# Transformer layer with rotary grouped-query attention and a ternary-weight gated feed-forward

A Trainium2 kernel in raw Bass, and a series of changes to it. Each change is traced through the code, then its result is given.

The kernel normalises `x`, projects it on the PE, rotates queries and keys on the DVE, and splits them into three bf16 parts that pass through DRAM into `QC` and `KA`. Attention then runs over `NB` = 64 blocks of eight steps: the PE writes scores to `PS[:, 0:4, :]`, the ACT takes exponentials into `PF`, Pool and DVE form the remainder `PR`, and the PE accumulates products with `VP` in banks 6 and 7. Tiles for the row maximum of later blocks alternate between banks 4 and 5, and the maxima return through `MT` in bank 4 as four extra rows of `QC`. After the blocks, `turn`, `context_half` and `project` form the output projection, and a second normalisation feeds the `up` and `down` matmuls with ternary weights. Each engine runs its own program, and counted semaphores order the shared buffers.

## The inputs

The reference program's inputs, by name, type and shape:

~~~text
L0_attn_x: float32 [1, 2048, 256]
L0_attn_W_attn: float32 [256, 576]
L0_attn_W_out: float32 [1024, 256]
L0_attn_b_out: float32 [256]
L0_ffn_w1: float32 [704, 256]
L0_ffn_w2: float32 [704, 256]
L0_ffn_w3: float32 [256, 704]
~~~

## The kernel

This version passes the check below.

~~~python
import concourse.bass as bass
from concourse import mybir
from contextlib import ExitStack
import numpy as np
fp32 = mybir.dt.float32
bf16 = mybir.dt.bfloat16
fp16 = mybir.dt.float16
u32 = mybir.dt.uint32
ALU = mybir.AluOpType
ACT = mybir.ActivationFunctionType
AX = mybir.AxisListType
L, D = 2048, 256
NH, NKV, DK, DV = 16, 4, 16, 64
HF = DK // 2
FF = 704
P = 128
NT = L // P
NC = L // 512
DC = D // P
NB = NH * NC
STEPS = NT // 2
KROWS = 6 * DK
MROW = KROWS
QROWS = KROWS + 4
SHIFT = 8.3125
VW = 130
POOLW = 704
FCH = [(i * P, min(P, FF - i * P)) for i in range((FF + P - 1) // P)]
OC = NH * DV // P
PRW = 129
NR = NC * 3
PSLOTS = 6
TERMS = [(0, 0), (0, 1), (1, 0), (1, 1), (0, 2), (2, 0)]
def layer(nc, x, w_qkv, w_out, b_out, w1t, w2t, w3t, cos_t, sin_t, ksin_t, ident, out):
    q_parts = nc.dram_tensor("q_parts", (3, 2, P, L), bf16, kind="Internal").ap()
    k_parts = nc.dram_tensor("k_parts", (3, 2, NKV * HF, L), bf16, kind="Internal").ap()
    ctx = ExitStack()
    with ctx:
        def sb(name, shape, dt):
            return ctx.enter_context(nc.sbuf_tensor(name, shape, dt))
        def sem(name):
            return ctx.enter_context(nc.semaphore(name))
        QC = sb("QC", [P, NB, 512], bf16)
        KA = sb("KA", [P, NKV * L], bf16)
        VP = sb("VP", [P, NT, NKV, VW], fp16)
        PF = sb("PF", [P, 4, 1024], fp32)
        PR = sb("PR", [P, 4, 1024], fp16)
        MX = sb("MX", [P, 4, 4], fp32)
        NM = sb("NM", [P, 4], fp32)
        R1 = sb("R1", [P, 4], fp32)
        MP = sb("MP", [P, 4, 4], bf16)
        EV = sb("EV", [P, 4, 129], fp32)
        CS = sb("CS", [P, 4, DV], fp32)
        RR = sb("RR", [P, 4], fp32)
        XS = sb("XS", [P, NT, D], fp32)
        WO = sb("WO", [P, OC, D], fp32)
        WT = sb("WT", [P, 2 * DC * FF + len(FCH) * D], fp16)
        W1Q = WT[:, 0:DC * FF].rearrange("p (c n) -> p c n", c=DC)
        W2Q = WT[:, DC * FF:2 * DC * FF].rearrange("p (c n) -> p c n", c=DC)
        W3Q = WT[:, 2 * DC * FF:].rearrange("p (c n) -> p c n", c=len(FCH))
        PT = sb("PT", [P, PSLOTS, 3, 512], bf16)
        XNT = sb("XNT", [P, DC, L], fp32)
        ID = sb("ID", [P, P], fp32)
        IDB = sb("IDB", [P, P], bf16)
        ONES = sb("ONES", [P, P], fp32)
        BO = sb("BO", [P, D], fp32)
        ST = sb("ST", [P, NT, 6], fp32)
        MV = sb("MV", [P, NT, 2], fp32)
        RS = sb("RS", [P, 6, NT], fp32)
        WS = sb("WS", [P, 16], fp32)
        SC = sb("SC", [P, 8], fp32)
        QCF = QC[:, :, :].rearrange("p b n -> p (b n)").bitcast(fp32)
        XN = PF[:, :, :].rearrange("p a b -> p (a b)").rearrange("p (t n) -> p t n", t=NT)
        VF = PF[:, :, :].rearrange("p a b -> p (a b)")
        COS = WO[:, :, :].rearrange("p c n -> p (c n)")
        SIN = WT[:, 0:2 * L].bitcast(fp32)
        KSIN = QCF[:, 8192:10240]
        RT = QCF[:, 10240:15360].rearrange("p (s n) -> p s n", n=512)
        WQ = PR[:, :, :].rearrange("p a b -> p (a b)").bitcast(fp32)[:, 0:1280].rearrange("p (c n) -> p c n", c=DC)
        QF = QC[:, :, :].rearrange("p b n -> p (b n)").bitcast(fp32).rearrange("p (b i e) -> p b i e", b=NB, i=4)
        CT = KA[:, :].bitcast(fp32).rearrange("p (r i c t) -> p r i c t", r=2, i=2, c=OC)
        X2 = PF[:, :, :].rearrange("p a b -> p (a b)").rearrange("p (t n) -> p t n", t=NT)
        T2H = PR[:, :, :].rearrange("p a b -> p (a b)").rearrange("p (c t) -> p c t", c=DC)
        T2L = XNT[:, 0, :].bitcast(fp16).rearrange("p (c t) -> p c t", c=DC)
        HP = QCF[:, 0:6144].bitcast(fp16).rearrange("p (r q f t) -> p r q f t", r=2, q=2, f=len(FCH))
        SG = QCF[:, 8192:9216].rearrange("p (r t) -> p r t", r=2)
        HD = QCF[:, 9216:11264].rearrange("p (r t) -> p r t", r=4)
        PHI = PF[:, :, :].rearrange("p a b -> p (a b)").bitcast(bf16)\
            .rearrange("p (a b two) -> p a b two", a=4, two=2)[:, :, :, 1]
        PTF = PT[:, :, :, :].rearrange("p a b c -> p (a b c)").bitcast(fp32)
        RW1, RW2, RW3 = PTF[:, 0:DC * FF], PTF[:, DC * FF:2 * DC * FF], \
            PTF[:, 2 * DC * FF:2 * DC * FF + len(FCH) * D]
        PS = ctx.enter_context(nc.psum_tensor("PS", [P, 8, 512], fp32))
        SCO = PS[:, 0:4, :]
        ACC = PS[:, 6:8, :].rearrange("p b (i n) -> p (b i) n", i=2)
        MT = PS[:, 4, :].bitcast(bf16)
        xin = [sem(f"xin{j}") for j in range(NC)]
        (wq_in, tab_in, id_in, bo_in, wo_in) = map(sem, ("wq_in", "tab_in", "id_in", "bo_in", "wo_in"))
        rw_in = [sem(f"rw_in{i}") for i in range(3)]
        (ones_set, idb_set, cst_set) = map(sem, ("ones_set", "idb_set", "cst_set"))
        dch = sem("dch")
        (std_a, xn_ready, tr_ready, xnt_a, rw_zero) = map(sem, ("std_a", "xn_ready", "tr_ready", "xnt_a", "rw_zero"))
        (k_ready, q_ready, v_ready, v_sb, roped, hi_a, rem_p, mid_a, low_p) = map(sem, (
            "k_ready", "q_ready", "v_ready", "v_sb", "roped", "hi_a", "rem_p", "mid_a", "low_p"))
        parts_out = [sem(f"parts_out{i}") for i in range(PSLOTS)]
        q_in = [sem(f"q_in{j}") for j in range(NC + 1)]
        (k_in, k_ones, amax_d, aall_p, vscale, v_hi, vp_ready) = map(sem, (
            "k_in", "k_ones", "amax_d", "aall_p", "vscale", "v_hi", "vp_ready"))
        (wabs, wsum, wgam, w_tern) = map(sem, ("wabs", "wsum", "wgam", "w_tern"))
        s_ready = sem("s_ready")
        e_done = sem("e_done")
        x_ready = sem("x_ready")
        x_read = sem("x_read")
        nm_d = sem("nm_d")
        mt_ready = sem("mt_ready")
        m_rows = sem("m_rows")
        r_pool = sem("r_pool")
        r_dve = sem("r_dve")
        pv_done = sem("pv_done")
        evac = sem("evac")
        rr_d = sem("rr_d")
        cs_p = sem("cs_p")
        norm_d = sem("norm_d")
        (var_d, bo_p) = map(sem, ("var_d", "bo_p"))
        (ct_ready, ct_a, ct_d, y_ready, y_read, t2_ready, t2_hi, t2_lo) = map(sem, (
            "ct_ready", "ct_a", "ct_d", "y_ready", "y_read", "t2_ready", "t2_hi", "t2_lo"))
        (x2_ready, std2_a, g_ready, sig_a, hid_d, hh_a, hl_d, o_ready, o_sb, o_out) = map(sem, (
            "x2_ready", "std2_a", "g_ready", "sig_a", "hid_d", "hh_a", "hl_d", "o_ready", "o_sb", "o_out"))
        block = ctx.enter_context(nc.Block())
        def kv_of(b):
            return b // (NB // NKV)
        def max_tiles(s):
            return [(1 if s < 2 else 2, (2 * s + 12) % 16 + n) for n in range(2)]
        def rotated(i):
            return (None, i, 64) if i < NC else ((i - NC) % 2, (i - NC) // 2, P)
        def sent(i):
            before = [16 * (2 if n < NC else 1) for n in range(i % PSLOTS, i + 1, PSLOTS)]
            return parts_out[i % PSLOTS], sum(before)
        def context_half(eng, copy, done, m, i, hp):
            eng.wait_ge(ct_ready, m + 1)
            if m >= 2 and hp == 0:
                eng.wait_ge(y_ready, 2 * (m - 1))
            copy(CT[64 * hp:64 * hp + 64, m % 2, i, :, :].rearrange("p (b c) t -> p b (c t)", b=2),
                 PS[64 * i:64 * i + 64, 2 * hp:2 * hp + 2, :]).then_inc(done, 1)
        @block.sync
        def _(sp):
            for j in range(NC):
                sp.dma_start(XS[:, 4 * j:4 * j + 4, :],
                             x[j * 512:(j + 1) * 512, :].rearrange("(t p) d -> p t d", p=P)).then_inc(xin[j], 16)
                if j == 0:
                    sp.dma_start(ID[:], ident).then_inc(id_in, 16)
                    sp.dma_start(WQ, w_qkv.rearrange("(c p) n -> p c n", p=P)).then_inc(wq_in, 16)
            sp.dma_start(COS, cos_t).then_inc(tab_in, 16)
            sp.dma_start(KSIN[64:128, :], ksin_t).then_inc(tab_in, 16)
            sp.dma_start(SIN, sin_t).then_inc(tab_in, 16)
            sp.dma_start(BO[:], b_out.partition_broadcast(P)).then_inc(bo_in, 16)
            def send(i):
                half, j, _ = rotated(i)
                tok = slice(j * 512, (j + 1) * 512)
                sp.wait_ge(low_p, i + 1)
                if half is None:
                    for h in range(2):
                        sp.dma_start(k_parts[:, h, :, tok].rearrange("q r n -> r q n"),
                                     PT[32 * h:32 * h + 32, i % PSLOTS, :, :]).then_inc(parts_out[i % PSLOTS], 16)
                else:
                    sp.dma_start(q_parts[:, half, :, tok].rearrange("q r n -> r q n"),
                                 PT[:, i % PSLOTS, :, :]).then_inc(parts_out[i % PSLOTS], 16)
            def rows_of(g, h):
                return slice(2 * HF * g + HF * h, 2 * HF * g + HF * h + HF)
            for i in range(NC):
                send(i)
            for i in range(NC):
                sp.wait_ge(*sent(i))
            for g, (_, kp) in enumerate(TERMS):
                for h in range(2):
                    sp.dma_start(KA[rows_of(g, h), :].rearrange("f (k t) -> f k t", k=NKV),
                                 k_parts[kp, h, :, :].rearrange("(k f) t -> f k t", f=HF)).then_inc(k_in, 16)
            heads = NH // 2
            for j in range(NC):
                for i in (NC + 2 * j, NC + 2 * j + 1):
                    send(i)
                for i in (NC + 2 * j, NC + 2 * j + 1):
                    sp.wait_ge(*sent(i))
                for g, (qp, _) in enumerate(TERMS):
                    for h in range(2):
                        sp.dma_start(QC[rows_of(g, h), j:heads * NC:NC, :],
                                     q_parts[qp, h, 0:heads * HF, j * 512:(j + 1) * 512]
                                     .rearrange("(a f) t -> f a t", f=HF)).then_inc(q_in[j], 16)
            for g, (qp, _) in enumerate(TERMS):
                for h in range(2):
                    sp.dma_start(QC[rows_of(g, h), heads * NC:, :].rearrange("f (a b) n -> f a (b n)", a=heads),
                                 q_parts[qp, h, heads * HF:, :].rearrange("(a f) t -> f a t", f=HF)).then_inc(q_in[NC], 16)
            sp.dma_start(WO[:, :, :], w_out.rearrange("(c p) n -> p c n", p=P)).then_inc(wo_in, 16)
            sp.dma_start(RW1.rearrange("p (c n) -> p c n", c=DC),
                         w1t.rearrange("(c p) n -> p c n", p=P)).then_inc(rw_in[0], 16)
            sp.dma_start(RW2.rearrange("p (c n) -> p c n", c=DC),
                         w2t.rearrange("(c p) n -> p c n", p=P)).then_inc(rw_in[1], 16)
            nf = FF // P
            sp.dma_start(RW3[:, 0:nf * D].rearrange("p (c n) -> p c n", c=nf),
                         w3t[0:nf * P, :].rearrange("(c p) n -> p c n", p=P)).then_inc(rw_in[2], 16)
            sp.dma_start(RW3[0:FF - nf * P, nf * D:], w3t[nf * P:, :]).then_inc(rw_in[2], 16)
            for n in range(NT):
                sp.wait_ge(o_sb, n + 1)
                sp.dma_start(out[n * P:(n + 1) * P, :], XS[:, n, :]).then_inc(o_out, 16)
            sp.wait_ge(o_out, 16 * NT)
        @block.gpsimd
        def _(pool):
            nc.gpsimd.memset(KA[MROW:MROW + 4, :], 1.0).then_inc(k_ones, 1)
            pool.wait_ge(k_ones, 1)
            nc.gpsimd.memset(ONES[:], 1.0).then_inc(ones_set, 1)
            nc.gpsimd.memset(VP[:, :, :, DV:DV + 1], 1.0).then_inc(cst_set, 1)
            nc.gpsimd.memset(MP[:, :, 3:4], SHIFT).then_inc(cst_set, 1)
            pool.wait_ge(cst_set, 2)
            def remainder(i):
                _, _, rows = rotated(i)
                pool.wait_ge(hi_a, i + 1)
                if i >= 3:
                    pool.wait_ge(low_p, i - 2)
                nc.gpsimd.tensor_tensor(RT[0:rows, 7 + i % 3, :], RT[0:rows, 4 + i % 3, :],
                                        PT[0:rows, i % PSLOTS, 0, :], ALU.subtract).then_inc(rem_p, 1)
            def low(i):
                _, _, rows = rotated(i)
                pool.wait_ge(mid_a, i + 1)
                nc.gpsimd.tensor_tensor(PT[0:rows, i % PSLOTS, 2, :], RT[0:rows, 7 + i % 3, :],
                                        PT[0:rows, i % PSLOTS, 1, :], ALU.subtract).then_inc(low_p, 1)
            for i in range(NR + 1):
                if i < NR:
                    remainder(i)
                if i >= 1:
                    low(i - 1)
                if i == NC:
                    pool.wait_ge(amax_d, 1)
                    nc.gpsimd.partition_all_reduce(SC[:, 1:2], SC[:, 0:1], P,
                                                   bass.bass_isa.ReduceOp.max).then_inc(aall_p, 1)
            for i in range(NR - PSLOTS, NR):
                pool.wait_ge(*sent(i))
            nc.gpsimd.memset(RW3[64:128, (FF // P) * D:], 0.0).then_inc(rw_zero, 1)
            pool.wait_ge(rw_zero, 1)
            def pool_block(b, first=False):
                for s in range(STEPS):
                    t = 8 * b + s
                    pool.wait_ge(e_done, t + 1)
                    if not (first and s < 4):
                        pool.wait_ge(pv_done, t - 3)
                    nc.gpsimd.tensor_tensor(PR[:, s % 4, 0:POOLW], PF[:, s % 4, 0:POOLW], PHI[:, s % 4, 0:POOLW],
                                            ALU.subtract).then_inc(r_pool, 1)
                    if s == 3 and not first:
                        add_parts(b - 1)
            def add_parts(b):
                pool.wait_ge(evac, b + 1)
                nc.gpsimd.tensor_tensor(CS[:, :, :], EV[:, :, 0:DV], EV[:, :, DV + 1:129], ALU.add).then_inc(cs_p, 1)
            pool_block(0, first=True)
            with pool.Fori(1, NB - 2) as b:
                pool_block(b)
            pool_block(NB - 2)
            pool_block(NB - 1)
            add_parts(NB - 1)
            pool.wait_ge(bo_in, 16)
            for n in range(NT):
                nc.gpsimd.tensor_tensor(XS[:, n, :], XS[:, n, :], BO[:, :], ALU.add).then_inc(bo_p, 1)
        @block.scalar
        def _(act):
            def hi(i):
                _, _, rows = rotated(i)
                act.wait_ge(roped, i + 1)
                if i >= PSLOTS:
                    act.wait_ge(*sent(i - PSLOTS))
                nc.scalar.copy(PT[0:rows, i % PSLOTS, 0, :], RT[0:rows, 4 + i % 3, :]).then_inc(hi_a, 1)
            def mid(i):
                _, _, rows = rotated(i)
                act.wait_ge(rem_p, i + 1)
                nc.scalar.copy(PT[0:rows, i % PSLOTS, 1, :], RT[0:rows, 7 + i % 3, :]).then_inc(mid_a, 1)
            def v_out(n):
                act.wait_ge(v_ready, n + 1)
                nc.scalar.copy(VF[:, n * 512:(n + 1) * 512], PS[:, 6 + n % 2, :]).then_inc(v_sb, 1)
            def v_high():
                act.wait_ge(vscale, 1)
                nc.scalar.activation(VP[:, :, :, 0:DV].rearrange("p t k e -> p (t k) e"),
                                     VF.rearrange("p (a e) -> p a e", e=DV), ACT.Copy, scale=SC[:, 5:6]).then_inc(v_hi, 1)
            def square_root(j, done):
                act.wait_ge(var_d, len(sqrts) + 1)
                nc.scalar.activation(RS[:, 1, 4 * j:4 * j + 4], RS[:, 0, 4 * j:4 * j + 4], ACT.Sqrt).then_inc(done, 1)
                sqrts.append(j)
            sqrts = []
            for j in range(NC):
                square_root(j, std_a)
                act.wait_ge(tr_ready, j + 1)
                for c in range(DC):
                    nc.scalar.copy(XNT[:, c, j * 512:(j + 1) * 512], PS[:, 2 * (j % 2) + c, :]).then_inc(xnt_a, 1)
                if j >= 1:
                    hi(j - 1)
                if j >= 2:
                    mid(j - 2)
            for n in range(2):
                v_out(n)
            hi(NC - 1)
            mid(NC - 2)
            for n in range(2, 2 * NC):
                v_out(n)
                if n == 3:
                    mid(NC - 1)
            for i in range(NC, NR):
                hi(i)
                mid(i)
                if i == NC + 1:
                    v_high()
            def take_out(b):
                act.wait_ge(pv_done, 8 * b + 8)
                nc.scalar.copy(EV[:, :, :], ACC[:, :, 0:129]).then_inc(evac, 1)
            def max_rows(b):
                act.wait_ge(mt_ready, b + 1)
                nc.scalar.copy(QC[MROW:MROW + 4, bass.ds(b, 1), :].rearrange("p o n -> p (o n)"),
                               MT[MROW:MROW + 4, 0:512]).then_inc(m_rows, 1)
            def act_block(b, first=False, ahead=2):
                for s in range(STEPS):
                    t = 8 * b + s
                    act.wait_ge(s_ready, t + 1)
                    if not (first and s < 4):
                        act.wait_ge(pv_done, t - 3)
                    nc.scalar.activation(PF[:, s % 4, :].rearrange("p (k n) -> p k n", k=2),
                                         SCO[:, 2 * (s % 2):2 * (s % 2) + 2, :], ACT.Exp).then_inc(e_done, 1)
                    if s == 1 and not first:
                        take_out(b - 1)
                    if s == 6 and ahead >= 1:
                        max_rows(b + 1)
            max_rows(0)
            act.wait_ge(vp_ready, 1)
            act_block(0, first=True)
            with act.Fori(1, NB - 2) as b:
                act_block(b)
            act_block(NB - 2, ahead=1)
            act_block(NB - 1, ahead=0)
            take_out(NB - 1)
            w_abs = (W1Q, W2Q, W3Q)
            def norm_high(j):
                for c in range(DC):
                    act.wait_ge(t2_ready, 2 * j + c + 1)
                    nc.scalar.copy(T2H[:, c, j * 512:(j + 1) * 512], PS[:, 6 + c, :]).then_inc(t2_hi, 1)
            for m in range(NT // 2):
                for hp in range(2):
                    context_half(act, nc.scalar.copy, ct_a, m, 0, hp)
                if m < 3:
                    act.wait_ge(rw_in[m], 16 if m < 2 else 32)
                    if m == 2:
                        act.wait_ge(rw_zero, 1)
                    nc.scalar.activation(w_abs[m].rearrange("p c n -> p (c n)").bitcast(bf16), (RW1, RW2, RW3)[m],
                                         ACT.Abs, accum_out=WS[:, m:m + 1]).then_inc(wabs, 1)
                if m % 2 == 0 and m >= 2:
                    square_root(m // 2 - 1, std2_a)
                if m % 2 == 1 and m >= 3:
                    norm_high(m // 2 - 1)
            square_root(NC - 1, std2_a)
            norm_high(NC - 1)
            def hidden_hi(i):
                j, f = divmod(i, len(FCH))
                act.wait_ge(hid_d, i + 1)
                if j >= 2:
                    act.wait_ge(o_ready, 4 * (j - 1))
                rows = FCH[f][1]
                nc.scalar.copy(HP[0:rows, j % 2, 0, f, :], HD[0:rows, i % 4, :]).then_inc(hh_a, 1)
            NG = NC * len(FCH)
            for i in range(NG + 1):
                if i < NG:
                    rows = FCH[i % len(FCH)][1]
                    act.wait_ge(g_ready, i + 1)
                    if i >= 2:
                        act.wait_ge(hid_d, i - 1)
                    nc.scalar.activation(SG[0:rows, i % 2, :], PS[0:rows, 2 * (i % 3), :],
                                         ACT.Sigmoid).then_inc(sig_a, 1)
                if i >= 1:
                    hidden_hi(i - 1)
        @block.vector
        def _(dve):
            count = [0]
            def step(ins):
                ins.then_inc(dch, 1)
                count[0] += 1
                return count[0]
            def need(n):
                dve.wait_ge(dch, n)
            def rstd(j, std, n):
                r = [RS[:, k, 4 * j:4 * j + 4] for k in range(6)]
                nc.vector.tensor_scalar(r[0], MV[:, 4 * j:4 * j + 4, 1], 1e-5, None, ALU.add).then_inc(var_d, 1)
                dve.wait_ge(var_d, n)
                dve.wait_ge(std, j + 1)
                need(step(nc.vector.reciprocal(r[2], r[1])))
                need(step(nc.vector.tensor_tensor(r[3], r[2], r[2], ALU.mult)))
                need(step(nc.vector.tensor_tensor(r[4], r[3], r[0], ALU.mult)))
                need(step(nc.vector.tensor_scalar(r[3], r[4], -0.5, 1.5, ALU.mult, ALU.add)))
                need(step(nc.vector.tensor_tensor(r[5], r[2], r[3], ALU.mult)))
            def normalised(j, to, done):
                for n in range(4 * j, 4 * j + 4):
                    nc.vector.tensor_scalar(to[:, n, :], XS[:, n, :], MV[:, n, 0:1], RS[:, 5, n:n + 1],
                                            ALU.subtract, ALU.mult).then_inc(done, 1)
            def layer_norm(j):
                dve.wait_ge(xin[j], 16)
                for n in range(4 * j, 4 * j + 4):
                    at = step(nc.vector.bn_stats(ST[:, n, :], XS[:, n, :]))
                for n in range(4 * j, 4 * j + 4):
                    need(at - 3 + n - 4 * j)
                    last = step(nc.vector.bn_aggr(MV[:, n, :], ST[:, n, :]))
                need(last)
                rstd(j, std_a, j + 1)
                normalised(j, XN, xn_ready)
            def rope(i):
                half, j, rows = rotated(i)
                tok = slice(j * 512, (j + 1) * 512)
                p1, p2 = 2 * (i % 2), 2 * (i % 2) + 1
                if i >= 2:
                    dve.wait_ge(roped, i - 1)
                if i >= 3:
                    dve.wait_ge(hi_a, i - 2)
                    dve.wait_ge(rem_p, i - 2)
                if half is None:
                    dve.wait_ge(k_ready, j + 1)
                    kp = PS[:, 4 + j % 2, :]
                    step(nc.vector.tensor_tensor(RT[0:64, p1, :], kp[0:64, :], COS[0:64, tok], ALU.mult))
                    need(step(nc.vector.tensor_tensor(RT[0:64, p2, :], kp[64:128, :], KSIN[64:128, tok], ALU.mult)))
                else:
                    dve.wait_ge(q_ready, j + 1)
                    qa, qb = PS[:, 2 * half + j % 2, :], PS[:, 2 * (1 - half) + j % 2, :]
                    step(nc.vector.tensor_tensor(RT[:, p1, :], qa, COS[:, tok], ALU.mult))
                    need(step(nc.vector.tensor_tensor(RT[:, p2, :], qb, SIN[:, tok], ALU.mult)))
                nc.vector.tensor_tensor(RT[0:rows, 4 + i % 3, :], RT[0:rows, p1, :], RT[0:rows, p2, :],
                                        ALU.subtract if half == 0 else ALU.add).then_inc(roped, 1)
            layer_norm(0)
            dve.wait_ge(id_in, 16)
            nc.vector.tensor_copy(IDB[:], ID[:]).then_inc(idb_set, 1)
            dve.wait_ge(tab_in, 48)
            for j in range(1, NC):
                layer_norm(j)
                rope(j - 1)
            rope(NC - 1)
            dve.wait_ge(v_sb, 8)
            nc.vector.tensor_reduce(SC[:, 0:1], VF, AX.X, ALU.max, apply_absolute_value=True).then_inc(amax_d, 1)
            rope(NC)
            rope(NC + 1)
            dve.wait_ge(aall_p, 1)
            need(step(nc.vector.tensor_scalar(SC[:, 2:3].bitcast(u32), SC[:, 1:2].bitcast(u32), 0x7f800000, None,
                                              ALU.bitwise_and)))
            need(step(nc.vector.tensor_scalar(SC[:, 3:4], SC[:, 2:3], 2.0 ** -100, 2.0 ** 126, ALU.max, ALU.min)))
            need(step(nc.vector.reciprocal(SC[:, 4:5], SC[:, 3:4])))
            step(nc.vector.tensor_scalar(SC[:, 6:7], SC[:, 3:4], 2.0 ** -13, None, ALU.mult))
            nc.vector.tensor_scalar(SC[:, 5:6], SC[:, 4:5], 2.0 ** 13, None, ALU.mult).then_inc(vscale, 1)
            for i in range(NC + 2, NR):
                rope(i)
                if i == NC + 4:
                    dve.wait_ge(v_hi, 1)
                    dve.wait_ge(vscale, 1)
                    nc.vector.scalar_tensor_tensor(
                        out=VP[:, :, :, DV + 1:VW - 1].rearrange("p t k e -> p (t k) e"),
                        in0=VF.rearrange("p (a e) -> p a e", e=DV), scalar=SC[:, 5:6],
                        in1=VP[:, :, :, 0:DV].rearrange("p t k e -> p (t k) e"),
                        op0=ALU.mult, op1=ALU.subtract).then_inc(vp_ready, 1)
            def maximum(b, u):
                dve.wait_ge(x_ready, 16 * b + u + 1)
                if u == 0 and not (isinstance(b, int) and b == 0):
                    dve.wait_ge(nm_d, 5 * b - 4)
                nc.vector.tensor_reduce(MX[:, u // 4, u % 4:u % 4 + 1], PS[:, 4 + u % 2, :], AX.X,
                                        ALU.max).then_inc(x_read, 1)
            def split_max(b, k):
                if k == 0:
                    dve.wait_ge(x_read, 16 * b + 16)
                    ins = nc.vector.tensor_reduce(NM[:, :], MX[:, :, :], AX.X, ALU.max, negate=True)
                else:
                    dve.wait_ge(nm_d, 5 * b + k)
                    ins = (None,
                           lambda: nc.vector.tensor_copy(MP[:, :, 0], NM[:, :]),
                           lambda: nc.vector.tensor_tensor(R1[:, :], NM[:, :], MP[:, :, 0], ALU.subtract),
                           lambda: nc.vector.tensor_copy(MP[:, :, 1], R1[:, :]),
                           lambda: nc.vector.tensor_tensor(MP[:, :, 2], R1[:, :], MP[:, :, 1], ALU.subtract))[k]()
                ins.then_inc(nm_d, 1)
            def normalise(b, k):
                if k == 0:
                    dve.wait_ge(evac, b + 1)
                    nc.vector.reciprocal(RR[:, :], EV[:, :, DV]).then_inc(rr_d, 1)
                else:
                    dve.wait_ge(rr_d, b + 1)
                    dve.wait_ge(cs_p, b + 1)
                    rr = RR[:, :].rearrange("p (i o) -> p i o", o=1).to_broadcast([P, 4, DV])
                    nc.vector.scalar_tensor_tensor(
                        out=QF[:, bass.ds(b, 1), :, :].rearrange("p o i e -> p (o i) e"), in0=CS[:, :, :],
                        scalar=SC[:, 6:7], in1=rr, op0=ALU.mult, op1=ALU.mult).then_inc(norm_d, 1)
            def dve_block(b, first=False, ahead=2):
                for s in range(STEPS):
                    t = 8 * b + s
                    dve.wait_ge(e_done, t + 1)
                    if not (first and s < 4):
                        dve.wait_ge(pv_done, t - 3)
                    nc.vector.tensor_tensor(PR[:, s % 4, POOLW:], PF[:, s % 4, POOLW:], PHI[:, s % 4, POOLW:],
                                            ALU.subtract).then_inc(r_dve, 1)
                    for n, (d, u) in enumerate(max_tiles(s)):
                        if d <= ahead:
                            maximum(b + d, u)
                        if ahead >= 1 and (s, n) in ((1, 1), (2, 0), (2, 1), (3, 0), (3, 1)):
                            split_max(b + 1, 2 * s + n - 3)
                    if not first and s in (4, 6):
                        normalise(b - 1, s // 2 - 2)
            for u in range(16):
                maximum(0, u)
            for k in range(5):
                split_max(0, k)
            for u in range(12):
                maximum(1, u)
            dve_block(0, first=True)
            with dve.Fori(1, NB - 2) as b:
                dve_block(b)
            dve_block(NB - 2, ahead=1)
            dve_block(NB - 1, ahead=0)
            for k in range(2):
                normalise(NB - 1, k)
            def ternary(i):
                raw, q = ((RW1, W1Q), (RW2, W2Q), (RW3, W3Q))[i]
                need(step(nc.vector.tensor_scalar(raw, raw, WS[:, 12 + i:13 + i], -1.0, ALU.mult, ALU.max)))
                need(step(nc.vector.tensor_scalar(raw, raw, 1.0, 12582912.0, ALU.min, ALU.add)))
                nc.vector.tensor_scalar(q.rearrange("p c n -> p (c n)"), raw, -12582912.0, None,
                                        ALU.add).then_inc(w_tern, 1)
            def norm_low(j):
                for c in range(DC):
                    dve.wait_ge(t2_hi, 2 * j + c + 1)
                    tok = slice(j * 512, (j + 1) * 512)
                    nc.vector.tensor_tensor(T2L[:, c, tok], PS[:, 6 + c, :], T2H[:, c, tok],
                                            ALU.subtract).then_inc(t2_lo, 1)
            for hp in range(2):
                context_half(dve, nc.vector.tensor_copy, ct_d, 0, 1, hp)
            for n in range(NT):
                if n == 8:
                    dve.wait_ge(wsum, 1)
                    need(step(nc.vector.tensor_scalar(WS[:, 8:11], PS[:, 4, 256:259], 1.0 / (D * FF), 1e-8,
                                                      ALU.mult, ALU.add)))
                    nc.vector.reciprocal(WS[:, 12:15], WS[:, 8:11]).then_inc(wgam, 1)
                    dve.wait_ge(wgam, 1)
                if n % 2 == 0 and n < NT - 2:
                    for hp in range(2):
                        context_half(dve, nc.vector.tensor_copy, ct_d, n // 2 + 1, 1, hp)
                dve.wait_ge(y_ready, n + 1)
                dve.wait_ge(bo_p, n + 1)
                need(step(nc.vector.tensor_tensor(XS[:, n, :], XS[:, n, :], PS[:, 4 + n % 2, 0:D], ALU.add)))
                need(step(nc.vector.bn_stats(ST[:, n, :], XS[:, n, :])))
                nc.vector.bn_aggr(MV[:, n, :], ST[:, n, :]).then_inc(y_read, 1)
                if n % 4 == 3:
                    dve.wait_ge(y_read, n + 1)
                    rstd(n // 4, std2_a, NC + n // 4 + 1)
                    normalised(n // 4, X2, x2_ready)
                if n % 4 == 1 and n >= 5:
                    norm_low(n // 4 - 1)
                if n in (10, 12, 14):
                    ternary(n // 2 - 5)
            norm_low(NC - 1)
            NG = NC * len(FCH)
            def hidden_lo(i):
                j, f = divmod(i, len(FCH))
                rows = FCH[f][1]
                dve.wait_ge(hh_a, i + 1)
                nc.vector.tensor_tensor(HP[0:rows, j % 2, 1, f, :], HD[0:rows, i % 4, :], HP[0:rows, j % 2, 0, f, :],
                                        ALU.subtract).then_inc(hl_d, 1)
            def results(j):
                for i in range(4):
                    n = 4 * j + i
                    dve.wait_ge(o_ready, n + 1)
                    nc.vector.tensor_tensor(XS[:, n, :], XS[:, n, :], PS[:, 6 + n % 2, 0:D], ALU.add).then_inc(o_sb, 1)
            for i in range(NG):
                rows = FCH[i % len(FCH)][1]
                dve.wait_ge(sig_a, i + 1)
                if i >= 4:
                    dve.wait_ge(hl_d, i - 3)
                nc.vector.tensor_tensor(HD[0:rows, i % 4, :], SG[0:rows, i % 2, :], PS[0:rows, 2 * (i % 3) + 1, :],
                                        ALU.mult).then_inc(hid_d, 1)
                if i >= 1:
                    hidden_lo(i - 1)
                if i % len(FCH) == len(FCH) - 1 and i >= len(FCH):
                    results(i // len(FCH) - 1)
            hidden_lo(NG - 1)
            results(NC - 1)
        @block.tensor
        def _(pe):
            pe.wait_ge(id_in, 16)
            for j in range(NC):
                tok = slice(j * 512, (j + 1) * 512)
                if j >= 2:
                    pe.wait_ge(xnt_a, 2 * (j - 1))
                for i in range(4):
                    n = 4 * j + i
                    pe.wait_ge(xn_ready, n + 1)
                    for c in range(DC):
                        last = nc.tensor.transpose(PS[:, 2 * (j % 2) + c, i * P:(i + 1) * P],
                                                   XN[:, n, c * P:(c + 1) * P], ID[:])
                last.then_inc(tr_ready, 1)
                if j == 0:
                    pe.wait_ge(wq_in, 16)
                pe.wait_ge(xnt_a, 2 * (j + 1))
                if j >= 2:
                    pe.wait_ge(roped, j - 1)
                for c in range(DC):
                    last = nc.tensor.matmul(PS[:, 4 + j % 2, :], WQ[:, c, 0:P], XNT[:, c, tok],
                                            start=c == 0, stop=c == DC - 1)
                last.then_inc(k_ready, 1)
            for n in range(2 * NC):
                if n >= 2:
                    pe.wait_ge(v_sb, n - 1)
                for i in range(2):
                    tt = 2 * n + i
                    for c in range(DC):
                        last = nc.tensor.matmul(PS[:, 6 + n % 2, i * D:(i + 1) * D], XNT[:, c, tt * P:(tt + 1) * P],
                                                WQ[:, c, 3 * P:3 * P + NKV * DV], start=c == 0, stop=c == DC - 1)
                last.then_inc(v_ready, 1)
            for j in range(NC):
                tok = slice(j * 512, (j + 1) * 512)
                if j >= 2:
                    pe.wait_ge(roped, NC + 2 * (j - 1))
                for half in range(2):
                    for c in range(DC):
                        last = nc.tensor.matmul(PS[:, 2 * half + j % 2, :], WQ[:, c, P * (1 + half):P * (2 + half)],
                                                XNT[:, c, tok], start=c == 0, stop=c == DC - 1)
                last.then_inc(q_ready, 1)
            def max_tile(b, u):
                i, c = divmod(u, 4)
                if not (isinstance(b, int) and b == 0 and u < 2):
                    pe.wait_ge(x_read, 16 * b + u - 1)
                nc.tensor.matmul(PS[:, 4 + u % 2, :],
                                 QC[0:KROWS, bass.ds(b, 1), i * P:(i + 1) * P].rearrange("p o n -> p (o n)"),
                                 KA[0:KROWS, bass.ds(kv_of(b) * L + c * 512, 512)],
                                 start=True, stop=True).then_inc(x_ready, 1)
            def max_transposes(b):
                pe.wait_ge(nm_d, 5 * b + 5)
                for i in range(4):
                    last = nc.tensor.transpose(MT[MROW:MROW + 4, i * P:(i + 1) * P], MP[:, i, :], IDB[:])
                last.then_inc(mt_ready, 1)
            def scores(b, s):
                for k in range(2):
                    last = nc.tensor.matmul(SCO[:, 2 * (s % 2) + k, :],
                                            KA[0:QROWS, bass.ds(kv_of(b) * L + (2 * s + k) * P, P)],
                                            QC[0:QROWS, bass.ds(b, 1), :].rearrange("p o n -> p (o n)"),
                                            start=True, stop=True)
                last.then_inc(s_ready, 1)
            def product(b, s, k):
                for i in range(4):
                    col = k * 512 + i * P
                    for w, (p, cols) in enumerate(((PHI, 129), (PR, PRW))):
                        last = nc.tensor.matmul(
                            ACC[:, i, 0:cols], p[:, s % 4, col:col + P],
                            VP[:, 2 * s + k, bass.ds(kv_of(b), 1), 0:cols].rearrange("p o e -> p (o e)"),
                            start=(s == 0 and k == 0 and i % 2 == 0 and w == 0),
                            stop=(s == STEPS - 1 and k == 1 and w == 1), skip_group_check=True)
                return last
            def pe_block(b, first=False, ahead=2):
                for s in range(STEPS):
                    t = 8 * b + s
                    if s < STEPS - 2 or ahead >= 1:
                        pe.wait_ge(e_done, t + 1)
                        if s < STEPS - 2:
                            scores(b, s + 2)
                        else:
                            if s == STEPS - 2:
                                pe.wait_ge(m_rows, b + 2)
                            scores(b + 1, s - (STEPS - 2))
                    for n, (d, u) in enumerate(max_tiles(s)):
                        if d <= ahead:
                            if s == 5 and n == 0:
                                pe.wait_ge(m_rows, b + 2)
                            max_tile(b + d, u)
                    if s == 0 and not first:
                        pe.wait_ge(evac, b)
                    pe.wait_ge(r_pool, t + 1)
                    product(b, s, 0)
                    if s == 4 and ahead >= 1:
                        if ahead >= 2:
                            pe.wait_ge(x_read, 16 * (b + 2) + 5)
                        max_transposes(b + 1)
                    pe.wait_ge(r_dve, t + 1)
                    product(b, s, 1).then_inc(pv_done, 1)
            pe.wait_ge(k_in, 16 * 2 * len(TERMS))
            pe.wait_ge(roped, NC)
            pe.wait_ge(q_in[0], 16 * 2 * len(TERMS))
            pe.wait_ge(k_ones, 1)
            pe.wait_ge(idb_set, 1)
            pe.wait_ge(cst_set, 2)
            for u in range(16):
                max_tile(0, u)
            pe.wait_ge(x_read, 16)
            max_transposes(0)
            pe.wait_ge(m_rows, 1)
            pe.wait_ge(roped, NR)
            pe.wait_ge(q_in[1], 16 * 2 * len(TERMS))
            for u in range(12):
                max_tile(1, u)
                if u in (0, 6):
                    scores(0, u // 6)
            pe.wait_ge(vp_ready, 1)
            pe.wait_ge(q_in[2], 16 * 2 * len(TERMS))
            pe_block(0, first=True)
            pe.wait_ge(q_in[3], 16 * 2 * len(TERMS))
            pe.wait_ge(q_in[4], 16 * 2 * len(TERMS))
            with pe.Fori(1, NB - 2) as b:
                pe_block(b)
            pe_block(NB - 2, ahead=1)
            pe_block(NB - 1, ahead=0)
            def turn(m):
                if m >= 1:
                    pe.wait_ge(ct_a, 2 * m)
                    pe.wait_ge(ct_d, 2 * m)
                pe.wait_ge(norm_d, (NH - 1) * NC + m // 2 + 1)
                for h in range(NH):
                    hp, c = h % 2, h // 2
                    last = nc.tensor.transpose(
                        PS[:, 2 * hp + c // 4, (c % 4) * P:(c % 4 + 1) * P],
                        QF[:, h * NC + m // 2, 2 * (m % 2):2 * (m % 2) + 2, :].rearrange("p i e -> p (i e)"), ID[:])
                last.then_inc(ct_ready, 1)
            def project(n):
                if n % 2 == 0:
                    pe.wait_ge(ct_a, n + 2)
                    pe.wait_ge(ct_d, n + 2)
                if n >= 2:
                    pe.wait_ge(y_read, n - 1)
                for c in range(OC):
                    last = nc.tensor.matmul(PS[:, 4 + n % 2, 0:D], CT[:, n // 2 % 2, n % 2, c, :], WO[:, c, :],
                                            start=c == 0, stop=c == OC - 1)
                last.then_inc(y_ready, 1)
            def second_turn(j):
                if j >= 1:
                    pe.wait_ge(t2_lo, 2 * j)
                for c in range(DC):
                    for i in range(4):
                        pe.wait_ge(x2_ready, 4 * j + i + 1)
                        last = nc.tensor.transpose(PS[:, 6 + c, i * P:(i + 1) * P],
                                                   X2[:, 4 * j + i, c * P:(c + 1) * P], ID[:])
                    last.then_inc(t2_ready, 1)
            pe.wait_ge(e_done, 8 * NB)
            pe.wait_ge(wo_in, 16)
            turn(0)
            for m in range(NT // 2):
                if m + 1 < NT // 2:
                    turn(m + 1)
                if m == 4:
                    pe.wait_ge(wgam, 1)
                project(2 * m)
                if m % 2 == 0 and m >= 2:
                    second_turn(m // 2 - 1)
                project(2 * m + 1)
                if m == 3:
                    pe.wait_ge(ones_set, 1)
                    pe.wait_ge(wabs, 3)
                    pe.wait_ge(y_read, 7)
                    nc.tensor.matmul(PS[:, 4, 256:259], ONES[:], WS[:, 0:3], start=True, stop=True).then_inc(wsum, 1)
            def up(i):
                j, f = divmod(i, len(FCH))
                h0, rows = FCH[f]
                tok = slice(j * 512, (j + 1) * 512)
                if i >= 3:
                    pe.wait_ge(hid_d, i - 2)
                for w, wq in enumerate((W1Q, W2Q)):
                    for c in range(DC):
                        for k, part in enumerate((T2H, T2L)):
                            last = nc.tensor.matmul(PS[0:rows, 2 * (i % 3) + w, :], wq[:, c, h0:h0 + rows],
                                                    part[:, c, tok], start=(c == 0 and k == 0),
                                                    stop=(c == DC - 1 and k == 1))
                last.then_inc(g_ready, 1)
            def down(j):
                pe.wait_ge(hl_d, (j + 1) * len(FCH))
                for i in range(4):
                    n = 4 * j + i
                    if n >= 2:
                        pe.wait_ge(o_sb, n - 1)
                    for f, (_, rows) in enumerate(FCH):
                        for k in range(2):
                            last = nc.tensor.matmul(PS[:, 6 + n % 2, 0:D], HP[0:rows, j % 2, k, f, i * P:(i + 1) * P],
                                                    W3Q[0:rows, f, :], start=(f == 0 and k == 0),
                                                    stop=(f == len(FCH) - 1 and k == 1))
                    last.then_inc(o_ready, 1)
            pe.wait_ge(w_tern, 3)
            for j in range(NC):
                if j == 0:
                    pe.wait_ge(y_read, NT)
                pe.wait_ge(t2_lo, 2 * (j + 1))
                for f in range(len(FCH)):
                    up(j * len(FCH) + f)
                    if j == 0 and f == 2:
                        second_turn(NC - 1)
                if j == 1:
                    pe.wait_ge(t2_lo, 2 * NC)
                if j >= 1:
                    down(j - 1)
            down(NC - 1)
def kernel(**inputs):
    import concourse.bacc as bacc
    from concourse.bass_utils import run_bass_kernel_spmd
    def arr(name):
        return np.ascontiguousarray(inputs["L0_" + name])
    w = arr("attn_W_attn")
    qd, kd = NH * DK, NKV * DK
    qcols = np.arange(qd).reshape(NH, 2, HF)
    kcols = qd + np.arange(kd).reshape(NKV, 2, HF)
    order = np.concatenate([kcols[:, 0].ravel(), kcols[:, 1].ravel(), kcols[:, 1].ravel(), kcols[:, 0].ravel(), qcols[:, 0].ravel(), qcols[:, 1].ravel(),
                            np.arange(qd + kd, w.shape[1])])
    inv = (np.float32(1.0) / np.float32(10000.0) ** (np.arange(0, DK, 2, dtype=np.float32) / np.float32(DK)))
    ang = inv.astype(np.float32)[:, None] * np.arange(L, dtype=np.float32)[None, :]
    half = np.float32(DK ** -0.25)
    arrays = {
        "x": arr("attn_x").reshape(L, D),
        "w_qkv": np.ascontiguousarray(w[:, order]),
        "w_out": arr("attn_W_out"),
        "b_out": arr("attn_b_out").reshape(1, D),
        "w1t": np.ascontiguousarray(arr("ffn_w1").T),
        "w2t": np.ascontiguousarray(arr("ffn_w2").T),
        "w3t": np.ascontiguousarray(arr("ffn_w3").T),
        "cos_t": np.tile(np.cos(ang) * half, (P // HF, 1)),
        "sin_t": np.tile(np.sin(ang) * half, (P // HF, 1)),
        "ksin_t": np.concatenate([np.tile(np.sin(ang) * -half, (NKV, 1)), np.tile(np.sin(ang) * half, (NKV, 1))]),
        "ident": np.eye(P, dtype=np.float32),
    }
    nc = bacc.Bacc("TRN2", target_bir_lowering=False, num_devices=1)
    args = [nc.dram_tensor(n + "_dram", a.shape, fp32, kind="ExternalInput").ap() for n, a in arrays.items()]
    out = nc.dram_tensor("out_dram", (L, D), fp32, kind="ExternalOutput").ap()
    layer(nc, *args, out)
    r = run_bass_kernel_spmd(nc, [{n + "_dram": a for n, a in arrays.items()}], core_ids=[0])
    return r.results[0]["out_dram"].reshape(1, L, D)
~~~

## The check

Each version is built for the chip and then run in the instruction-level simulator with its race detector on. The run must end, and the outputs must be finite and agree with the reference within bounds. A version can fail by a data race (a PSUM bank conflict among them), a semaphore race, a deadlock, NaN or inf, wrong values, a read of memory that it has not written, or a refusal by the build. The simulator fills memory that was never written with NaN and refuses most reads of bytes that still belong to an earlier tile.

## Change 1, to the kernel above

~~~diff
--- before.py
+++ after.py
@@ -81,7 +81,7 @@
         CT = KA[:, :].bitcast(fp32).rearrange("p (r i c t) -> p r i c t", r=2, i=2, c=OC)
         X2 = PF[:, :, :].rearrange("p a b -> p (a b)").rearrange("p (t n) -> p t n", t=NT)
         T2H = PR[:, :, :].rearrange("p a b -> p (a b)").rearrange("p (c t) -> p c t", c=DC)
-        T2L = XNT[:, 0, :].bitcast(fp16).rearrange("p (c t) -> p c t", c=DC)
+        T2L = KA[:, 4096:8192].bitcast(fp16).rearrange("p (c t) -> p c t", c=DC)
         HP = QCF[:, 0:6144].bitcast(fp16).rearrange("p (r q f t) -> p r q f t", r=2, q=2, f=len(FCH))
         SG = QCF[:, 8192:9216].rearrange("p (r t) -> p r t", r=2)
         HD = QCF[:, 9216:11264].rearrange("p (r t) -> p r t", r=4)
@@ -524,15 +524,15 @@
             for hp in range(2):
                 context_half(dve, nc.vector.tensor_copy, ct_d, 0, 1, hp)
             for n in range(NT):
+                if n % 2 == 0 and n < NT - 2:
+                    for hp in range(2):
+                        context_half(dve, nc.vector.tensor_copy, ct_d, n // 2 + 1, 1, hp)
                 if n == 8:
                     dve.wait_ge(wsum, 1)
                     need(step(nc.vector.tensor_scalar(WS[:, 8:11], PS[:, 4, 256:259], 1.0 / (D * FF), 1e-8,
                                                       ALU.mult, ALU.add)))
                     nc.vector.reciprocal(WS[:, 12:15], WS[:, 8:11]).then_inc(wgam, 1)
                     dve.wait_ge(wgam, 1)
-                if n % 2 == 0 and n < NT - 2:
-                    for hp in range(2):
-                        context_half(dve, nc.vector.tensor_copy, ct_d, n // 2 + 1, 1, hp)
                 dve.wait_ge(y_ready, n + 1)
                 dve.wait_ge(bo_p, n + 1)
                 need(step(nc.vector.tensor_tensor(XS[:, n, :], XS[:, n, :], PS[:, 4 + n % 2, 0:D], ALU.add)))
@@ -731,8 +731,6 @@
             for m in range(NT // 2):
                 if m + 1 < NT // 2:
                     turn(m + 1)
-                if m == 4:
-                    pe.wait_ge(wgam, 1)
                 project(2 * m)
                 if m % 2 == 0 and m >= 2:
                     second_turn(m // 2 - 1)
~~~

The change places `T2L` in `KA[:, 4096:8192]`, moves the DVE's `context_half` calls ahead of its `n == 8` step, and removes the PE's wait on `wgam`. Two things are to be checked: whether `T2L` and `CT` never hold live data in the same bytes of `KA`, and whether the DVE's read of `PS[:, 4, 256:259]` is ordered before `project(8)` writes that bank.

`CT` views the 16384 bytes of a `KA` partition with `r=2`, so `CT[:, 1]`, used by odd `m`, is bytes 8192 to 16383. `KA[:, 4096:8192]` is the same bytes. At `n = 5` the DVE runs `norm_low(0)`, whose first write, `T2L[:, 0, 0:512]`, covers the first 1024 of them: `CT[:, 1, 0, 0:2, :]`. `project(6)`, with `m = 3`, reads that part as its stationary operand.

The DVE has waited for `y_ready >= 6`, the end of `project(5)`, and for `t2_hi`, which leads back through `norm_high(0)` to `second_turn(0)`, issued before `project(5)`. `project(6)` in turn waits for `y_read >= 5`, given at `n = 4`. So the write to `KA` and the PE's read of it are unordered.

At `n = 8` the DVE waits in `context_half` for `turn(5)` before it reads `PS[:, 4, 256:259]`. `project(8)` follows `turn(5)` with `ct_d >= 10` and `y_read >= 7`, both given at `n = 6`. That read of bank 4 is a second unordered access, met after the fault at `n = 5`.

Verdict: it fails with a data race.

Result: the version failed with a data race.

~~~text
RaceCondition: Single-core race (core 0)
WRITE(KA) without proper synchronization with prior op READ(KA) which is PE instruction #10721, but this WRITE is only synchronized with PE instructions through #10704.
Prior Instruction I-3382 :  PE Matmult wait:S[y_read]>=5 out=[dt.float32@PS_set+2048:[[4096, 128], [1, 256]]] in=[dt.float32@WO_set:[[2048, 128], [1, 256]], dt.float32@KA_set+2048:[[4096, 128], [1, 128]]] start_tensor_calc=True stop_tensor_calc=False tile_size=(128, 128) tile_position=(0, 0) 
Current Instruction I-1572 : DVE TensorTensor wait:S[t2_hi]>=1 out=[dt.float16@KA_set+4096:[[8192, 128], [1, 512]]] in=[dt.float32@PS_set+3072:[[4096, 128], [1, 512]], dt.float16@PR_set:[[4096, 128], [1, 512]]] op=AluOpType.subtract  update:S[t2_lo]++1
~~~

## Change 2, to the kernel above

~~~diff
--- before.py
+++ after.py
@@ -24,9 +24,10 @@
 QROWS = KROWS + 4
 SHIFT = 8.3125
 VW = 130
-POOLW = 704
+POOLW = 736
 FCH = [(i * P, min(P, FF - i * P)) for i in range((FF + P - 1) // P)]
 OC = NH * DV // P
+AHEAD = 14
 PRW = 129
 NR = NC * 3
 PSLOTS = 6
@@ -130,7 +131,7 @@
         def kv_of(b):
             return b // (NB // NKV)
         def max_tiles(s):
-            return [(1 if s < 2 else 2, (2 * s + 12) % 16 + n) for n in range(2)]
+            return [(1 if s < 1 else 2, (2 * s + AHEAD) % 16 + n) for n in range(2)]
         def rotated(i):
             return (None, i, 64) if i < NC else ((i - NC) % 2, (i - NC) // 2, P)
         def sent(i):
@@ -489,18 +490,18 @@
                         dve.wait_ge(pv_done, t - 3)
                     nc.vector.tensor_tensor(PR[:, s % 4, POOLW:], PF[:, s % 4, POOLW:], PHI[:, s % 4, POOLW:],
                                             ALU.subtract).then_inc(r_dve, 1)
+                    if not first and s in (4, 5):
+                        normalise(b - 1, s - 4)
                     for n, (d, u) in enumerate(max_tiles(s)):
                         if d <= ahead:
                             maximum(b + d, u)
-                        if ahead >= 1 and (s, n) in ((1, 1), (2, 0), (2, 1), (3, 0), (3, 1)):
-                            split_max(b + 1, 2 * s + n - 3)
-                    if not first and s in (4, 6):
-                        normalise(b - 1, s // 2 - 2)
+                        if ahead >= 1 and 1 <= 2 * s + n <= 5:
+                            split_max(b + 1, 2 * s + n - 1)
             for u in range(16):
                 maximum(0, u)
             for k in range(5):
                 split_max(0, k)
-            for u in range(12):
+            for u in range(AHEAD):
                 maximum(1, u)
             dve_block(0, first=True)
             with dve.Fori(1, NB - 2) as b:
@@ -643,6 +644,10 @@
                             start=(s == 0 and k == 0 and i % 2 == 0 and w == 0),
                             stop=(s == STEPS - 1 and k == 1 and w == 1), skip_group_check=True)
                 return last
+            def tile(b, s, n, ahead):
+                d, u = max_tiles(s)[n]
+                if d <= ahead:
+                    max_tile(b + d, u)
             def pe_block(b, first=False, ahead=2):
                 for s in range(STEPS):
                     t = 8 * b + s
@@ -663,12 +668,17 @@
                         pe.wait_ge(evac, b)
                     pe.wait_ge(r_pool, t + 1)
                     product(b, s, 0)
+                    if s == 5:
+                        if ahead >= 2:
+                            pe.wait_ge(m_rows, b + 2)
+                        tile(b, s, 0, ahead)
+                    tile(b, s, 1, ahead)
+                    pe.wait_ge(r_dve, t + 1)
+                    product(b, s, 1).then_inc(pv_done, 1)
                     if s == 4 and ahead >= 1:
                         if ahead >= 2:
-                            pe.wait_ge(x_read, 16 * (b + 2) + 5)
+                            pe.wait_ge(x_read, 16 * (b + 2) + max_tiles(4)[0][1] + 1)
                         max_transposes(b + 1)
-                    pe.wait_ge(r_dve, t + 1)
-                    product(b, s, 1).then_inc(pv_done, 1)
             pe.wait_ge(k_in, 16 * 2 * len(TERMS))
             pe.wait_ge(roped, NC)
             pe.wait_ge(q_in[0], 16 * 2 * len(TERMS))
@@ -682,7 +692,7 @@
             pe.wait_ge(m_rows, 1)
             pe.wait_ge(roped, NR)
             pe.wait_ge(q_in[1], 16 * 2 * len(TERMS))
-            for u in range(12):
+            for u in range(AHEAD):
                 max_tile(1, u)
                 if u in (0, 6):
                     scores(0, u // 6)
@@ -691,8 +701,10 @@
             pe_block(0, first=True)
             pe.wait_ge(q_in[3], 16 * 2 * len(TERMS))
             pe.wait_ge(q_in[4], 16 * 2 * len(TERMS))
-            with pe.Fori(1, NB - 2) as b:
+            with pe.Fori(1, NB - 3, 2) as b:
                 pe_block(b)
+                pe_block(b + 1)
+            pe_block(NB - 3)
             pe_block(NB - 2, ahead=1)
             pe_block(NB - 1, ahead=0)
             def turn(m):
~~~

The change sets `AHEAD` to 14 and `POOLW` to 736, moves `split_max`, `normalise` and `max_transposes`, adds `tile` calls to `pe_block`, and steps the PE's `Fori` by two. Two things are to be checked: whether the PE issues each `max_tile` exactly once, in the order `maximum` counts on `x_ready`, and whether `MT` keeps its rows in `PS[:, 4, :]` until `max_rows` copies them.

Before the blocks the PE issues `max_tile(1, 0)` to `max_tile(1, 13)`, so `x_ready` stands at 30. In `pe_block(0)` at `s = 0`, `max_tiles(s)` gives `u` = 14 and 15. The loop over `max_tiles(s)` is still there and issues both, which takes `x_ready` to 32. After the eight matmuls of `product(b, s, 0)`, `tile(b, s, 1, ahead)` issues `max_tile(1, 15)` a second time. Its wait, `x_read >= 30`, is the one the first issue already passed.

On the DVE, `maximum(1, 15)` waits for `x_ready >= 32`, which the first issue satisfies, and reads `PS[:, 5, :]`. Its own increment brings `x_read` to 32, so `x_read >= 30` does not cover that read. The repeat writes bank 5 with nothing between the two. The Trainium skill's "PSUM — Partial Sum Buffer" states that two engines on one bank and quadrant collide without arbitration.

`MT` is kept: after `max_transposes` the next tile in bank 4, `u = 8` at `s = 5`, stands behind `pe.wait_ge(m_rows, b + 2)`. The break comes earlier, in the first step of block 0.

Verdict: it fails with a data race.

Result: the version failed with a data race.

~~~text
PsumBankConflict: PSUM bank conflict (core 0): DVE READ(PS) and the earlier PE WRITE(PS) both use PSUM bank 5, partitions 0-31, and nothing orders them: the earlier instruction is PE instruction #139 and engine DVE is only synchronized with PE instructions through #130. Two engines may not access one 2048-byte PSUM bank within the same 32-partition quadrant at the same time, reads included and whether or not their bytes overlap (here partitions 0-127 on PE and 0-127 on DVE): the bank is one single-ported RAM per partition and the hardware does not arbitrate. On trn2 the NEFF runs to completion and NRT reports TRAINIUM_NC_ERROR_TYPE_PSUM_COLLISION (NRT_EXEC_COMPLETED_WITH_ERR, code 1004), a colliding read can return corrupted data and a colliding Activation or DVE write is mostly dropped; measured for every pairing of a PE write, an Activation read or write and a DVE read or write in one block, clean across quadrants and across banks. Order the two with a semaphore wait, or put them on different banks. (neuron-cc's scheduler fences such pairs, in a pass concourse does not run; Tile serializes the accesses to each PSUM bank.)
[cut]
~~~

## Change 3, to the kernel above

~~~diff
--- before.py
+++ after.py
@@ -776,8 +776,6 @@
                     up(j * len(FCH) + f)
                     if j == 0 and f == 2:
                         second_turn(NC - 1)
-                if j == 1:
-                    pe.wait_ge(t2_lo, 2 * NC)
                 if j >= 1:
                     down(j - 1)
             down(NC - 1)
~~~

The change removes the PE's wait for `t2_lo` to reach `2 * NC` before `down(0)`. Two things are to be checked: whether the remaining waits order `down(0)`'s writes to `PS[:, 6:8, :]` after `norm_high(NC - 1)` and `norm_low(NC - 1)` have read those banks, and whether each `up` still runs only after the columns of `T2H` and `T2L` it reads are written.

`second_turn(3)` fills banks 6 and 7 after `up(2)`. `norm_high(3)` copies them and brings `t2_hi` to 8; `norm_low(3)` waits for 7 and then 8 before its two reads, so the ACT has finished both banks by the DVE's last read. Behind `norm_low(NC - 1)` in the DVE's program stand the products that add to `hid_d` and the subtractions that add to `hl_d`. `up(3)` waits for `hid_d >= 1`, and `down(0)` itself waits for `hl_d >= 6`. The Trainium skill's "PSUM — Partial Sum Buffer" calls the VectorE queue strict FIFO and says that an increment attached to an engine instruction fires on its completion. The sixth `hl_d` increment therefore stands behind both reads of `norm_low(3)`, and `down(0)` writes free banks.

`pe.wait_ge(t2_lo, 2 * (j + 1))` still opens every `j`, with 2, 4, 6 and 8. `norm_low` adds two counts per `j`, one per `c`, once its columns of `T2L` are written, and each follows a `t2_hi` wait for the matching columns of `T2H`. `up` reads only `part[:, c, tok]` of its own `j`, so both parts are complete when its matmuls start.

Verdict: it passes the check.

Result: the version passed the check.
